# Group normalisation, self-attention over pixels, and two residual adds

A Trainium2 kernel in raw Bass, and a series of changes to it. Each change is traced through the code, then its result is given.

The kernel handles 4 images of 256 channels by 4096 pixels as 64 chunks of 256 output columns, each swept in 8 groups of 4 key tiles. The tensor engine forms scores in `S`, the scalar engine copies them to `SC` and takes exponentials, the vector engine keeps the column maxima and subtracts them, and gpsimd builds the low fp16 halves `PL` and the residual `RES`. `weigh` accumulates the value products and the denominator in one of two `O` pairs, which `divide`, `scale_output`, `turn_output` and `add_residual` turn into the stored chunk. Projections for the next image are slotted into the late chunks of an image and the first chunk of the next, and borrow the idle `O` pair. Every order between engines is a hand-written semaphore count.

## The reference

~~~python
import numpy as np
import jax
import jax.numpy as jnp
def _softmax(x, axis=-1):
    return jax.nn.softmax(x, axis=axis)
def _gelu(x):
    return jax.nn.gelu(x, approximate=True)
def _silu(x):
    return jax.nn.silu(x)
def _sigmoid(x):
    return jax.nn.sigmoid(x)
def _layernorm(x, axis=-1, eps=1e-5):
    m = jnp.mean(x, axis=axis, keepdims=True)
    v = jnp.var(x, axis=axis, keepdims=True)
    return (x - m) / jnp.sqrt(v + eps)
def _scatter_add(tgt, idx, src, axis=0):
    return tgt.at[idx].add(src)
def _segment_sum(src, seg, n):
    return jax.ops.segment_sum(src, seg, n)
kernel_name = 'mk_conv_preact_d1_conv_nchw256_61aab5'
def setup_inputs(seed: int = 0):
    np.random.seed(seed)
    _w = jnp.asarray
    def _rec_inputs():
        import jax
        import jax.numpy as jnp
        _gk = jax.random.key(seed)
        x = -0.0002928 + 1 * jax.random.normal(jax.random.fold_in(_gk, 1), (4, 256, 64, 64), jnp.float32)
        return x
    x = _rec_inputs()
    def _L0_conv_setup():
        import jax, jax.numpy as jnp
        import numpy as np
        B, C, H, W = (4, 256, 64, 64)
        CQ = C // 4
        key = jax.random.key(seed)
        k1, k2, k3, k4, k5 = jax.random.split(key, 5)
        x = jax.random.normal(k1, (B, C, H, W), dtype=jnp.float32)
        Wq = jax.random.normal(k2, (CQ, C), dtype=jnp.float32) * (1.0 / np.sqrt(C))
        Wk = jax.random.normal(k3, (CQ, C), dtype=jnp.float32) * (1.0 / np.sqrt(C))
        Wv = jax.random.normal(k4, (C, C), dtype=jnp.float32) * (1.0 / np.sqrt(C))
        gamma = jax.random.normal(k5, (1,), dtype=jnp.float32)
        return {'x': x, 'Wq': Wq, 'Wk': Wk, 'Wv': Wv, 'gamma': gamma}
    _L0_conv_all = _L0_conv_setup()
    _L0_conv_in = {k: v for k, v in _L0_conv_all.items() if k in ('Wq', 'Wk', 'Wv', 'gamma', )}
    del _L0_conv_all
    return {
        "x": x,
        "L0_conv_Wq": _L0_conv_in["Wq"],
        "L0_conv_Wk": _L0_conv_in["Wk"],
        "L0_conv_Wv": _L0_conv_in["Wv"],
        "L0_conv_gamma": _L0_conv_in["gamma"],
    }
def reference(x, L0_conv_Wq, L0_conv_Wk, L0_conv_Wv, L0_conv_gamma):
    import jax
    import jax.numpy as jnp
    def _L0_conv_ref(x, Wq, Wk, Wv, gamma):
        import jax, jax.numpy as jnp
        import numpy as np
        B, C, H, W = (4, 256, 64, 64)
        CQ = C // 4
        size = x.shape
        xf = x.reshape(size[0], size[1], -1)
        f = jnp.einsum('qc,bcn->bqn', Wq, xf)
        g = jnp.einsum('qc,bcn->bqn', Wk, xf)
        h = jnp.einsum('vc,bcn->bvn', Wv, xf)
        scores = jnp.einsum('bqn,bqm->bnm', f, g)
        beta = jax.nn.softmax(scores, axis=1)
        o = jnp.einsum('bvn,bnm->bvm', h, beta)
        out = gamma[0] * o + xf
        return out.reshape(size)
    def _gn(v, G=32, eps=1e-5):
        B_, C_, H_, W_ = v.shape
        g = v.reshape(B_, G, C_ // G, H_, W_)
        m = jnp.mean(g, axis=(2, 3, 4), keepdims=True)
        s = jnp.var(g, axis=(2, 3, 4), keepdims=True)
        return ((g - m) / jnp.sqrt(s + eps)).reshape(v.shape)
    def _ln_c(v, eps=1e-6):
        m = jnp.mean(v, axis=1, keepdims=True)
        s = jnp.var(v, axis=1, keepdims=True)
        return (v - m) / jnp.sqrt(s + eps)
    def _ln_t(v, eps=1e-5):
        m = jnp.mean(v, axis=-1, keepdims=True)
        s = jnp.var(v, axis=-1, keepdims=True)
        return (v - m) / jnp.sqrt(s + eps)
    def _to_tokens(v):
        B_, C_, H_, W_ = v.shape
        return v.reshape(B_, C_, H_ * W_).transpose(0, 2, 1)
    def _from_tokens(t, like):
        B_, C_, H_, W_ = like.shape
        return t.transpose(0, 2, 1).reshape(B_, C_, H_, W_)
    x = x + _L0_conv_ref(_gn(x), L0_conv_Wq, L0_conv_Wk, L0_conv_Wv, L0_conv_gamma)
    return x
_drawn_inputs = setup_inputs
def setup_inputs(seed=0):
    import zlib
    import numpy as np
    out = dict(_drawn_inputs(seed))
    spreads = {}
    factors = {}
    for name, (base, spread) in spreads.items():
        noise = np.random.default_rng([zlib.crc32(name.encode()), seed]).standard_normal(out[name].shape)
        drawn = base * np.exp(spread * noise) if base else spread * noise
        out[name] = jnp.asarray(drawn.astype(out[name].dtype))
    for name, factor in factors.items():
        out[name] = (out[name] * factor).astype(out[name].dtype)
    return out
~~~

## The kernel

This version passes the check below.

~~~python
import concourse.bass as bass
from concourse import mybir
from contextlib import ExitStack
def groupnorm_attention(nc, x, wqT, wkT, wvT, gamma, out):
    f32, f16, i32 = mybir.dt.float32, mybir.dt.float16, mybir.dt.int32
    ALU, ACT, AX = mybir.AluOpType, mybir.ActivationFunctionType, mybir.AxisListType
    BATCH, C, N = x.shape
    P = 128
    H = C // P
    CQ = wqT.shape[1]
    M = 256
    CPB = N // M
    K = BATCH * CPB
    T = N // P
    GT = 4
    G = T // GT
    GW = GT * M
    MB2 = M // P
    RING = 4
    FGW = 512
    NFG = N // FGW
    NPC = 4
    PC = N // NPC
    VW = C + 2 + C
    VL0 = C + 2
    GN = 8
    NG = 32 // GN
    EPS = 1e-5
    SHIFT = 8.0
    RSQRT_GUESS = 0x5F3759DF
    COEF = 22
    COEF_VAR = 10
    SUB_LEAD = 4
    EXP_LEAD = 3
    FG_FIRST = CPB - 3
    V_FIRST = CPB - 1
    STAT_FIRST = 1
    VARS_AT = 5
    ROOTS_AT = 6
    NORM_FIRST = 7
    assert 2 * CQ == P and C == H * P and G == NFG == 8 and MB2 == 2 and CPB == 16
    FG_AT = {(FG_FIRST, 3 + i): i for i in range(5)} | {(FG_FIRST + 1, 3 + i): 5 + i for i in range(3)}
    V_AT = {(V_FIRST, 3 + i): i for i in range(4)}
    V_LATE = {(0, 3 + i): 4 + i for i in range(4)}
    xv = x.rearrange("b (h p) n -> b p h n", p=P)
    ov = out.rearrange("b (h p) n -> b p h n", p=P)
    with ExitStack() as ctx:
        def sb(name, shape, dt):
            return ctx.enter_context(nc.sbuf_tensor(name, shape, dt))
        def sem(name):
            return ctx.enter_context(nc.semaphore(name))
        F1 = sb("F1", [P, N], f16)
        G1 = sb("G1", [P, N], f16)
        GL = sb("GL", [P, N], f16)
        V = sb("V", [P, T * VW], f16)
        XH = sb("XH", [P, H, N], f16)
        XL = sb("XL", [P, H, N], f16)
        wqk = sb("wqk", [P, H, P], f32)
        wv = sb("wv", [P, H, C], f32)
        wqkh = sb("wqkh", [P, H, P], f16)
        wqkl = sb("wqkl", [P, H, P], f16)
        wvh = sb("wvh", [P, H, C], f16)
        wvl = sb("wvl", [P, H, C], f16)
        gam = sb("gam", [P, 1], f32)
        ident = sb("ident", [P, P], f32)
        SC = sb("SC", [P, 2 * T * M], f32)
        x0 = SC[:, T * M:2 * T * M].rearrange("p (h n) -> p h n", h=H)
        PH = sb("PH", [P, RING, GW], f16)
        PL = sb("PL", [P, RING, GW], f16)
        OSB = sb("OSB", [P, MB2, C], f32)
        RES = sb("RES", [P, 2, H, M], f32)
        xin = sb("xin", [P, H, PC], f32)
        xres = sb("xres", [P, H, M], f32)
        MX = sb("MX", [P, 2 * M], f32)
        mxc = sb("mxc", [P, MB2], f32)
        rden = sb("rden", [P, MB2], f32)
        stats = sb("stats", [P, H, NPC * 2, 6], f32)
        mv = sb("mv", [P, H, 2], f32)
        cm = sb("cm", [P, 32], f32)
        cv = sb("cv", [P, 32], f32)
        tm = sb("tm", [P, NG, GN], f32)
        tv = sb("tv", [P, NG, GN], f32)
        gmean = sb("gmean", [P, NG], f32)
        gvar = sb("gvar", [P, NG], f32)
        gr = sb("gr", [P, NG], f32)
        gt = sb("gt", [P, NG], f32)
        bm = sb("bm", [P, NG, GN], f32)
        br = sb("br", [P, NG, GN], f32)
        nmean = sb("nmean", [P, 32], f32)
        nrstd = sb("nrstd", [P, 32], f32)
        rscale = sb("rscale", [P, 2, H], f32)
        rbias = sb("rbias", [P, 2, H], f32)
        O = ctx.enter_context(nc.psum_tensor("O", [P, 2, MB2, 512], f32))
        S = ctx.enter_context(nc.psum_tensor("S", [P, GW], f32))
        XM = ctx.enter_context(nc.psum_tensor("XM", [P, 512], f32))
        MB = ctx.enter_context(nc.psum_tensor("MB", [P, 512], f32))
        w_in = sem("w_in")
        x0_in = [sem(f"x0_in{i}") for i in range(NPC)]
        xin_in = sem("xin_in")
        xres_in = sem("xres_in")
        out_stored = [sem("out_stored0"), sem("out_stored1")]
        consts = sem("consts")
        w_split = sem("w_split")
        w_hi = sem("w_hi")
        xin_read = sem("xin_read")
        x0_measured = sem("x0_measured")
        coef_step = sem("coef_step")
        coefs_ready = sem("coefs_ready")
        res_coefs = sem("res_coefs")
        xn_ready = sem("xn_ready")
        xh_ready = sem("xh_ready")
        xl_ready = [sem("xl_ready0"), sem("xl_ready1")]
        fg_ready = sem("fg_ready")
        fg_hi = sem("fg_hi")
        fg_done = sem("fg_done")
        v_ready = sem("v_ready")
        v_hi = sem("v_hi")
        v_done = sem("v_done")
        s_ready = sem("s_ready")
        s_stored = sem("s_stored")
        s_maxed = sem("s_maxed")
        mx_turned = sem("mx_turned")
        mxc_ready = sem("mxc_ready")
        mb_ready = sem("mb_ready")
        sub_ready = sem("sub_ready")
        exp_done = sem("exp_done")
        pl_ready = sem("pl_ready")
        weighed = sem("weighed")
        rden_ready = sem("rden_ready")
        osb_ready = sem("osb_ready")
        ot_ready = sem("ot_ready")
        res_ready = sem("res_ready")
        out_ready = sem("out_ready")
        block = ctx.enter_context(nc.Block())
        def sc(s):
            k, g = divmod(s, G)
            first = (k % 2) * T * M + g * GW
            return SC[:, first:first + GW]
        def piece(p):
            return slice(p * PC, (p + 1) * PC)
        def late_values(k, g):
            b, j = divmod(k, CPB)
            if (j, g) in V_AT and b + 1 < BATCH:
                return (b + 1) * G + V_AT[j, g]
            if (j, g) in V_LATE and b > 0:
                return b * G + V_LATE[j, g]
            return None
        def next_fg(k, g):
            b, j = divmod(k, CPB)
            if (j, g) in FG_AT and b + 1 < BATCH:
                return (b + 1) * NFG + FG_AT[j, g]
            return None
        @block.sync
        def _(sp):
            for q in range(NPC):
                sp.dma_start(x0[:, :, piece(q)], xv[0, :, :, piece(q)]).then_inc(x0_in[q], 16)
            sp.dma_start(wqk[:, :, 0:CQ], wqT.rearrange("(h p) q -> p h q", p=P)).then_inc(w_in, 16)
            sp.dma_start(wqk[:, :, CQ:P], wkT.rearrange("(h p) q -> p h q", p=P)).then_inc(w_in, 16)
            sp.dma_start(wv[:, :, :], wvT.rearrange("(h p) v -> p h v", p=P)).then_inc(w_in, 16)
            sp.dma_start(gam[:, :], gamma).then_inc(w_in, 16)
            def residual_input(k):
                b, j = divmod(k, CPB)
                sp.dma_start(xres[:, :, :], xv[b, :, :, j * M:(j + 1) * M]).then_inc(xres_in, 16)
            def store(k):
                b, j = divmod(k, CPB)
                sp.wait_ge(out_ready, k + 1)
                sp.dma_start(ov[b, :, :, j * M:(j + 1) * M], RES[:, k % 2, :, :]).then_inc(out_stored[k % 2], 16)
            def load(b, p):
                sp.dma_start(xin[:, :, :], xv[b, :, :, piece(p)]).then_inc(xin_in, 16)
            residual_input(0)
            for k in range(K):
                b, j = divmod(k, CPB)
                if k > 0:
                    store(k - 1)
                if k + 1 < K:
                    sp.wait_ge(res_ready, k + 1)
                    residual_input(k + 1)
                if b + 1 < BATCH:
                    p = j - STAT_FIRST + 1
                    if 0 <= p < NPC:
                        if p > 0:
                            sp.wait_ge(xin_read, b * NPC + p)
                        elif b > 0:
                            sp.wait_ge(xl_ready[1], NPC * (b + 1))
                            sp.wait_ge(xl_ready[0], NPC * (b + 1))
                        load(b + 1, p)
                    p = j - NORM_FIRST + 1
                    if j == STAT_FIRST + NPC - 1:
                        sp.wait_ge(xin_read, (b + 1) * NPC)
                        load(b + 1, 0)
                    elif 0 < p < NPC:
                        sp.wait_ge(xl_ready[1], NPC * (b + 1) + p)
                        load(b + 1, p)
            store(K - 1)
            for parity in range(2):
                sp.wait_ge(out_stored[parity], 16 * K // 2)
        @block.gpsimd
        def _(pool):
            pool.memset(V[:, :].rearrange("p (t w) -> p t w", w=VW)[:, :, C:C + 1], 1.0).then_inc(consts, 1)
            pool.memset(ident[:, :], 0.0).then_inc(consts, 1)
            pool.wait_ge(consts, 2)
            pool.affine_select(out=ident[:, :], in_=ident[:, :], compare_op=ALU.not_equal, fill=1.0,
                               base=0, pattern=[[-1, P]], channel_multiplier=1).then_inc(consts, 1)
            for q in range(NPC):
                pool.wait_ge(xh_ready, 2 * q + 2)
                pool.tensor_tensor(XL[:, 1, piece(q)], x0[:, 1, piece(q)], XH[:, 1, piece(q)],
                                   ALU.subtract).then_inc(xl_ready[1], 1)
            def low_weights(s):
                pool.wait_ge(exp_done, s + 1)
                pool.tensor_tensor(PL[:, s % RING, :], sc(s), PH[:, s % RING, :], ALU.subtract).then_inc(pl_ready, 1)
            def residual(k):
                b = k // CPB
                pool.wait_ge(res_coefs, b + 1)
                pool.wait_ge(xres_in, 16 * (k + 1))
                if k >= 2:
                    pool.wait_ge(out_stored[k % 2], 16 * (k // 2))
                for h in range(H):
                    r = pool.tensor_scalar(RES[:, k % 2, h, :], xres[:, h, :], rscale[:, b % 2, h:h + 1],
                                           rbias[:, b % 2, h:h + 1], ALU.mult, ALU.add)
                r.then_inc(res_ready, 1)
            def low_input(b, p):
                for h in range(H):
                    pool.wait_ge(xh_ready, 2 * (NPC * b + p) + h + 1)
                    pool.tensor_tensor(XL[:, h, piece(p)], xin[:, h, :], XH[:, h, piece(p)],
                                       ALU.subtract).then_inc(xl_ready[h], 1)
            for s in range(EXP_LEAD):
                low_weights(s)
            for n in range(K * G):
                k, g = divmod(n, G)
                b, j = divmod(k, CPB)
                if n + EXP_LEAD < K * G:
                    low_weights(n + EXP_LEAD)
                if g == 4:
                    residual(k)
                if g == 6 and b + 1 < BATCH and NORM_FIRST <= j < NORM_FIRST + NPC:
                    low_input(b + 1, j - NORM_FIRST)
        @block.tensor
        def _(pe):
            mm = nc.tensor.matmul
            def project_fg(u, o):
                b, i = divmod(u, NFG)
                for h in range(H):
                    pe.wait_ge(xl_ready[h], b * NPC + i // 2 + 1)
                n = slice(i * FGW, (i + 1) * FGW)
                for h in range(H):
                    mm(o, wqkh[:, h, :], XH[:, h, n], start=h == 0, stop=False)
                    mm(o, wqkl[:, h, :], XH[:, h, n], start=False, stop=False)
                    m = mm(o, wqkh[:, h, :], XL[:, h, n], start=False, stop=h == H - 1)
                m.then_inc(fg_ready, 1)
            def project_v(u, pair):
                g = u % G
                for i in range(GT):
                    t = g * GT + i
                    o = O[:, pair, i // 2, (i % 2) * C:(i % 2 + 1) * C]
                    for h in range(H):
                        xh, xl = XH[:, h, t * P:(t + 1) * P], XL[:, h, t * P:(t + 1) * P]
                        mm(o, xh, wvh[:, h, :], start=h == 0, stop=False)
                        mm(o, xh, wvl[:, h, :], start=False, stop=False)
                        m = mm(o, xl, wvh[:, h, :], start=False, stop=h == H - 1)
                m.then_inc(v_ready, 1)
            def scores(q):
                k, g = divmod(q, G)
                cols = slice((k % CPB) * M, (k % CPB + 1) * M)
                if q > 0:
                    pe.wait_ge(s_stored, q)
                for i in range(GT):
                    f = F1[:, (g * GT + i) * P:(g * GT + i + 1) * P]
                    mm(S[:, i * M:(i + 1) * M], f, G1[:, cols], start=True, stop=False)
                    m = mm(S[:, i * M:(i + 1) * M], f, GL[:, cols], start=False, stop=True)
                m.then_inc(s_ready, 1)
            def weigh(n):
                k, g = divmod(n, G)
                pe.wait_ge(pl_ready, n + 1)
                for i in range(GT):
                    t = g * GT + i
                    vh = V[:, t * VW:t * VW + C + 1]
                    vl = V[:, t * VW + VL0:t * VW + VL0 + C]
                    for m in range(MB2):
                        o = O[:, k % 2, m, :]
                        cols = slice(i * M + m * P, i * M + (m + 1) * P)
                        mm(o[:, 0:C + 1], PH[:, n % RING, cols], vh, start=t == 0, stop=False)
                        mm(o[:, 0:C], PH[:, n % RING, cols], vl, start=False, stop=False)
                        w = mm(o[:, 0:C + 1], PL[:, n % RING, cols], vh, start=False, stop=t == T - 1)
                w.then_inc(weighed, 1)
            def turn_maxima(c, bank):
                pe.wait_ge(s_maxed, 2 * G * (c + 1))
                for m in range(MB2):
                    for half in range(2):
                        r = nc.tensor.transpose(bank[:, m * M + half * P:m * M + (half + 1) * P],
                                                MX[:, half * M + m * P:half * M + (m + 1) * P], ident[:, :])
                r.then_inc(mx_turned, 1)
            def spread_maxima(c):
                pe.wait_ge(mxc_ready, c + 1)
                if c > 0:
                    pe.wait_ge(sub_ready, c * G)
                for m in range(MB2):
                    r = nc.tensor.transpose(MB[:, m * P:(m + 1) * P], mxc[:, m:m + 1].to_broadcast([P, P]),
                                            ident[:, :])
                r.then_inc(mb_ready, 1)
            def turn_output(k):
                pe.wait_ge(osb_ready, MB2 * (k + 1))
                for h in range(H):
                    for m in range(MB2):
                        r = nc.tensor.transpose(O[:, k % 2, 0, h * M + m * P:h * M + (m + 1) * P],
                                                OSB[:, m, h * P:(h + 1) * P], ident[:, :])
                r.then_inc(ot_ready, 1)
            pe.wait_ge(consts, 3)
            pe.wait_ge(w_split, 2)
            for i in range(NFG + 3):
                if i < NFG:
                    if i >= 4:
                        pe.wait_ge(fg_done, i - 3)
                    project_fg(i, O[:, i // 2 % 2, i % 2, :])
                if i >= 3:
                    pe.wait_ge(fg_done, i - 2)
                    scores(i - 3)
            for g in range(G):
                scores(G + g)
                if g == 1:
                    turn_maxima(0, O[:, 0, 1, :])
                    pe.wait_ge(mxc_ready, 1)
                if g == 3:
                    spread_maxima(0)
                if g >= 2:
                    pe.wait_ge(v_done, g - 1 if g < G - 1 else g)
                project_v(g, (g + 1) % 2 if g < G - 1 else 1)
            for n in range(K * G):
                k, g = divmod(n, G)
                b = k // CPB
                if g == 4 and k + 1 < K:
                    spread_maxima(k + 1)
                if k + 2 < K:
                    nb, i = divmod(k + 2, CPB)
                    if i == 0:
                        pe.wait_ge(fg_done, nb * NFG + g + 1)
                    scores(n + 2 * G)
                if g == 2:
                    if k > 0:
                        turn_output(k - 1)
                    elif k == 0:
                        pe.wait_ge(v_done, G)
                    if k + 1 < K:
                        turn_maxima(k + 1, O[:, (k + 1) % 2, 1, :])
                u = next_fg(k, g)
                if u is not None:
                    pe.wait_ge(out_ready, k)
                    pe.wait_ge(mxc_ready, k + 2)
                    pe.wait_ge(fg_done, u - 1)
                    project_fg(u, O[:, (k + 1) % 2, u % 2, :])
                u = late_values(k, g)
                if u is not None:
                    pe.wait_ge(out_ready, k)
                    pe.wait_ge(mxc_ready, k + 2)
                    pe.wait_ge(v_done, u)
                    project_v(u, (k + 1) % 2)
                if g == 0:
                    if k >= 2:
                        pe.wait_ge(out_ready, k - 1)
                    pe.wait_ge(mxc_ready, k + 1)
                    if k % CPB in (FG_FIRST + 1, FG_FIRST + 2):
                        pe.wait_ge(fg_done, min(b + 1, BATCH - 1) * NFG + (5 if k % CPB == FG_FIRST + 1 else 8))
                if g == 0 and k % CPB == 0:
                    pe.wait_ge(v_done, b * G + len(V_AT) if b else G - 1)
                if g == 0 and k % CPB == 1:
                    pe.wait_ge(v_done, (b + 1) * G)
                if b > 0 and k % CPB == 0 and g >= len(V_AT):
                    pe.wait_ge(v_done, b * G + g + 1)
                weigh(n)
            turn_output(K - 1)
        @block.scalar
        def _(act):
            def store(q):
                act.wait_ge(s_ready, q + 1)
                if q >= 2 * G:
                    act.wait_ge(pl_ready, q - 2 * G + 1)
                nc.scalar.activation(sc(q), S[:, :], ACT.Copy).then_inc(s_stored, 1)
            def exps(s):
                act.wait_ge(sub_ready, s + 1)
                if s >= RING:
                    act.wait_ge(weighed, s - RING + 1)
                nc.scalar.activation(PH[:, s % RING, :], sc(s), ACT.Exp, bias=SHIFT)
                nc.scalar.activation(sc(s), sc(s), ACT.Exp, bias=SHIFT).then_inc(exp_done, 1)
            def round_fg(u, o):
                n = slice(u % NFG * FGW, (u % NFG + 1) * FGW)
                act.wait_ge(fg_ready, u + 1)
                nc.scalar.copy(F1[0:CQ, n], o[0:CQ, :])
                nc.scalar.copy(G1[CQ:P, n], o[CQ:P, :])
                nc.scalar.copy(G1[0:CQ, n], o[CQ:P, :]).then_inc(fg_hi, 1)
            def round_v(u, pair):
                first = u % G * GT * VW
                vh = V[:, first:first + GT * VW].rearrange("p (t w) -> p t w", w=VW)[:, :, 0:C]
                act.wait_ge(v_ready, u + 1)
                nc.scalar.copy(vh, O[:, pair, :, :].rearrange("p m (t c) -> p (m t) c", c=C)).then_inc(v_hi, 1)
            act.wait_ge(w_in, 64)
            nc.scalar.copy(wqkh[:, :, :], wqk[:, :, :])
            nc.scalar.copy(wvh[:, :, :], wv[:, :, :]).then_inc(w_hi, 1)
            for q in range(NPC):
                act.wait_ge(xn_ready, q + 1)
                for h in range(H):
                    nc.scalar.copy(XH[:, h, piece(q)], x0[:, h, piece(q)]).then_inc(xh_ready, 1)
            for i in range(NFG + 3):
                if i < NFG:
                    round_fg(i, O[:, i // 2 % 2, i % 2, :])
                if i >= 3:
                    store(i - 3)
            for g in range(G):
                if g == 0:
                    for h in range(H):
                        act.wait_ge(xl_ready[h], NPC)
                store(G + g)
                round_v(g, (g + 1) % 2 if g < G - 1 else 1)
                if g >= G - EXP_LEAD:
                    exps(g - G + EXP_LEAD)
            for n in range(K * G):
                k, g = divmod(n, G)
                b, j = divmod(k, CPB)
                if k + 2 < K:
                    store(n + 2 * G)
                u = next_fg(k, g)
                if u is not None:
                    round_fg(u, O[:, (k + 1) % 2, u % 2, :])
                u = late_values(k, g)
                if u is not None:
                    round_v(u, (k + 1) % 2)
                if n + EXP_LEAD < K * G:
                    exps(n + EXP_LEAD)
                if g == 6 and b + 1 < BATCH and NORM_FIRST <= j < NORM_FIRST + NPC:
                    p = j - NORM_FIRST
                    act.wait_ge(xn_ready, (b + 1) * NPC + p + 1)
                    for h in range(H):
                        nc.scalar.copy(XH[:, h, piece(p)], xin[:, h, :]).then_inc(xh_ready, 1)
        @block.vector
        def _(dve):
            ve = nc.vector
            def stepper(n, before):
                done = [before]
                def step(ins):
                    done[0] += 1
                    ins.then_inc(coef_step, 1)
                    dve.wait_ge(coef_step, n * COEF + done[0])
                return step, done
            def group_variances(n):
                step, done = stepper(n, 0)
                for h in range(H):
                    last = ve.bn_aggr(mv[:, h, :], stats[:, h, :, :].rearrange("p a b -> p (a b)"))
                step(last)
                ve.tensor_copy(cm[:, 0:H], mv[:, :, 0])
                step(ve.tensor_copy(cv[:, 0:H], mv[:, :, 1]))
                flat = "p a b -> p (a b)"
                ve.transpose(tm[:, :, :].rearrange(flat), cm[:, :])
                step(ve.transpose(tv[:, :, :].rearrange(flat), cv[:, :]))
                step(ve.tensor_reduce(gmean[:, :], tm[:, :, :], axis=AX.X, op=ALU.add))
                step(ve.tensor_scalar(gmean[:, :], gmean[:, :], 1.0 / GN, None, ALU.mult))
                spread = gmean[:, :].unsqueeze(2).to_broadcast([P, NG, GN])
                ve.tensor_copy(bm[:, :, :], spread)
                step(ve.tensor_tensor(tm[:, :, :], tm[:, :, :], spread, ALU.subtract))
                step(ve.tensor_tensor(tm[:, :, :], tm[:, :, :], tm[:, :, :], ALU.mult))
                step(ve.tensor_tensor(tv[:, :, :], tv[:, :, :], tm[:, :, :], ALU.add))
                step(ve.tensor_reduce(gvar[:, :], tv[:, :, :], axis=AX.X, op=ALU.add))
                step(ve.tensor_scalar(gvar[:, :], gvar[:, :], 1.0 / GN, EPS, ALU.mult, ALU.add))
                assert done[0] == COEF_VAR
            def inverse_roots(n):
                step, done = stepper(n, COEF_VAR)
                flat = "p a b -> p (a b)"
                step(ve.tensor_scalar(gt[:, :].bitcast(i32), gvar[:, :].bitcast(i32), 1, None,
                                      ALU.logical_shift_right))
                step(ve.tensor_scalar(gr[:, :].bitcast(i32), gt[:, :].bitcast(i32), -1.0, float(RSQRT_GUESS),
                                      ALU.mult, ALU.add))
                for _ in range(3):
                    step(ve.scalar_tensor_tensor(gt[:, :], gr[:, :], -0.5, gr[:, :], ALU.mult, ALU.mult))
                    step(ve.tensor_tensor(gt[:, :], gt[:, :], gvar[:, :], ALU.mult))
                    step(ve.scalar_tensor_tensor(gr[:, :], gt[:, :], 1.5, gr[:, :], ALU.add, ALU.mult))
                ve.transpose(nmean[:, :], bm[:, :, :].rearrange(flat))
                step(ve.tensor_copy(br[:, :, :], gr[:, :].unsqueeze(2).to_broadcast([P, NG, GN])))
                assert done[0] == COEF
                ve.transpose(nrstd[:, :], br[:, :, :].rearrange(flat)).then_inc(coefs_ready, 1)
                dve.wait_ge(coefs_ready, n + 1)
                ve.tensor_scalar(rscale[:, n % 2, :], nrstd[:, 0:H], 1.0, None, ALU.add)
                ve.scalar_tensor_tensor(rbias[:, n % 2, :], nmean[:, 0:H], -1.0, nrstd[:, 0:H],
                                        ALU.mult, ALU.mult).then_inc(res_coefs, 1)
            def normalise(buf, h):
                return ve.tensor_scalar(buf, buf, nmean[:, h:h + 1], nrstd[:, h:h + 1], ALU.subtract, ALU.mult)
            def maximum(q, half):
                g = q % G
                part = sc(q)[:, half * 2 * M:(half + 1) * 2 * M]
                if half == 0:
                    dve.wait_ge(s_stored, q + 1)
                if q > 0 or half > 0:
                    dve.wait_ge(s_maxed, 2 * q + half)
                if g == 0 and half == 0:
                    ve.tensor_copy(XM[:, :], part).then_inc(s_maxed, 1)
                    return
                if g == G - 1 and half == 1:
                    if q >= 2 * G:
                        dve.wait_ge(mx_turned, q // G)
                    ve.tensor_tensor(MX[:, :], part, XM[:, :], ALU.max).then_inc(s_maxed, 1)
                else:
                    ve.tensor_tensor(XM[:, :], part, XM[:, :], ALU.max).then_inc(s_maxed, 1)
            def column_maxima(c, bank):
                dve.wait_ge(mx_turned, c + 1)
                if c > 0:
                    dve.wait_ge(mb_ready, c)
                ve.tensor_reduce(mxc[:, :], bank.rearrange("p (m n) -> p m n", m=MB2), axis=AX.X,
                                 op=ALU.max).then_inc(mxc_ready, 1)
            def subtract(s):
                k = s // G
                dve.wait_ge(mb_ready, k + 1)
                tile = sc(s).rearrange("p (i m) -> p i m", i=GT)
                ve.tensor_tensor(tile, tile, MB[:, 0:M].unsqueeze(1).to_broadcast([P, GT, M]),
                                 ALU.subtract).then_inc(sub_ready, 1)
            def low_fg(u, o):
                n = slice(u % NFG * FGW, (u % NFG + 1) * FGW)
                dve.wait_ge(fg_hi, u + 1)
                ve.tensor_tensor(F1[CQ:P, n], o[0:CQ, :], F1[0:CQ, n], ALU.subtract)
                ve.tensor_tensor(GL[0:CQ, n], o[CQ:P, :], G1[CQ:P, n], ALU.subtract)
                ve.tensor_tensor(GL[CQ:P, n], o[CQ:P, :], G1[CQ:P, n], ALU.subtract).then_inc(fg_done, 1)
            def low_v(u, pair):
                first = u % G * GT * VW
                group = V[:, first:first + GT * VW].rearrange("p (t w) -> p t w", w=VW)
                dve.wait_ge(v_hi, u + 1)
                ve.tensor_tensor(group[:, :, VL0:VL0 + C], O[:, pair, :, :].rearrange("p m (t c) -> p (m t) c", c=C),
                                 group[:, :, 0:C], ALU.subtract).then_inc(v_done, 1)
            def divide(k):
                dve.wait_ge(weighed, (k + 1) * G)
                ve.reciprocal(rden[:, :], O[:, k % 2, :, C]).then_inc(rden_ready, 1)
            def scale_output(k):
                dve.wait_ge(rden_ready, k + 1)
                if k > 0:
                    dve.wait_ge(ot_ready, k)
                for m in range(MB2):
                    ve.tensor_scalar(OSB[:, m, :], O[:, k % 2, m, 0:C], rden[:, m:m + 1], gam[:, :],
                                     ALU.mult, ALU.mult).then_inc(osb_ready, 1)
            def add_residual(k):
                dve.wait_ge(res_ready, k + 1)
                dve.wait_ge(ot_ready, k + 1)
                ve.tensor_tensor(RES[:, k % 2, :, :], O[:, k % 2, 0, :].rearrange("p (h m) -> p h m", h=H),
                                 RES[:, k % 2, :, :], ALU.add).then_inc(out_ready, 1)
            ve.memset(cm[:, :], 0.0)
            ve.memset(cv[:, :], 1.0)
            for q in range(NPC):
                dve.wait_ge(x0_in[q], 16)
                for a in range(2 * q, 2 * q + 2):
                    for h in range(H):
                        last = ve.bn_stats(stats[:, h, a, :], x0[:, h, a * 512:(a + 1) * 512])
            last.then_inc(x0_measured, 1)
            dve.wait_ge(x0_measured, 1)
            group_variances(0)
            inverse_roots(0)
            for q in range(NPC + 1):
                if q < NPC:
                    for h in range(H):
                        last = normalise(x0[:, h, piece(q)], h)
                    last.then_inc(xn_ready, 1)
                if q > 0:
                    dve.wait_ge(xh_ready, 2 * q)
                    ve.tensor_tensor(XL[:, 0, piece(q - 1)], x0[:, 0, piece(q - 1)], XH[:, 0, piece(q - 1)],
                                     ALU.subtract).then_inc(xl_ready[0], 1)
                if q == 0:
                    dve.wait_ge(w_hi, 1)
                    ve.tensor_tensor(wqkl[:, :, :], wqk[:, :, :], wqkh[:, :, :], ALU.subtract).then_inc(w_split, 1)
                    ve.tensor_tensor(wvl[:, :, :], wv[:, :, :], wvh[:, :, :], ALU.subtract).then_inc(w_split, 1)
            for i in range(NFG + 3):
                if i < NFG:
                    low_fg(i, O[:, i // 2 % 2, i % 2, :])
                if i >= 3:
                    maximum(i - 3, 0)
                    maximum(i - 3, 1)
            for g in range(G):
                if g == 1:
                    column_maxima(0, O[:, 0, 1, :])
                if g < G - 1:
                    maximum(G + g, 0)
                low_v(g, (g + 1) % 2 if g < G - 1 else 1)
                if g < G - 1:
                    maximum(G + g, 1)
                if g >= G - SUB_LEAD:
                    subtract(g - G + SUB_LEAD)
            for n in range(K * G):
                k, g = divmod(n, G)
                b, j = divmod(k, CPB)
                q = n + 2 * G - 1
                if q < K * G:
                    maximum(q, 0)
                if g == 0 and k > 0:
                    divide(k - 1)
                if n + SUB_LEAD < K * G:
                    subtract(n + SUB_LEAD)
                if g == 0 and k > 0:
                    scale_output(k - 1)
                if q < K * G:
                    maximum(q, 1)
                if g == 2:
                    if k + 1 < K:
                        column_maxima(k + 1, O[:, (k + 1) % 2, 1, :])
                    if k > 0:
                        add_residual(k - 1)
                u = next_fg(k, g)
                if u is not None:
                    low_fg(u, O[:, (k + 1) % 2, u % 2, :])
                u = late_values(k, g)
                if u is not None:
                    low_v(u, (k + 1) % 2)
                if g == 5 and b + 1 < BATCH:
                    if STAT_FIRST <= j < STAT_FIRST + NPC:
                        p = j - STAT_FIRST
                        dve.wait_ge(xin_in, 16 * (2 * NPC * b + p + 1))
                        for a in range(2):
                            for h in range(H):
                                last = ve.bn_stats(stats[:, h, 2 * p + a, :], xin[:, h, a * 512:(a + 1) * 512])
                        last.then_inc(xin_read, 1)
                    if j == VARS_AT:
                        dve.wait_ge(xin_read, (b + 1) * NPC)
                        group_variances(b + 1)
                    if j == ROOTS_AT:
                        inverse_roots(b + 1)
                    if NORM_FIRST <= j < NORM_FIRST + NPC:
                        p = j - NORM_FIRST
                        dve.wait_ge(xin_in, 16 * (2 * NPC * b + NPC + p + 1))
                        for h in range(H):
                            last = normalise(xin[:, h, :], h)
                        last.then_inc(xn_ready, 1)
            divide(K - 1)
            scale_output(K - 1)
            add_residual(K - 1)
def kernel(**inputs):
    import numpy as np
    import concourse.bacc as bacc
    from concourse.bass_utils import run_bass_kernel_spmd
    f32 = mybir.dt.float32
    x = np.ascontiguousarray(inputs["x"])
    b, c, hh, ww = x.shape
    arrays = {
        "x": x.reshape(b, c, hh * ww),
        "wqT": np.ascontiguousarray(np.transpose(inputs["L0_conv_Wq"])),
        "wkT": np.ascontiguousarray(np.transpose(inputs["L0_conv_Wk"])),
        "wvT": np.ascontiguousarray(np.transpose(inputs["L0_conv_Wv"])),
        "gamma": np.ascontiguousarray(np.broadcast_to(np.asarray(inputs["L0_conv_gamma"]).reshape(1, 1), (128, 1))),
    }
    nc = bacc.Bacc("TRN2", target_bir_lowering=False, num_devices=1)
    args = [nc.dram_tensor(n, a.shape, f32, kind="ExternalInput").ap() for n, a in arrays.items()]
    out = nc.dram_tensor("out", (b, c, hh * ww), f32, kind="ExternalOutput").ap()
    groupnorm_attention(nc, *args, out)
    r = run_bass_kernel_spmd(nc, [arrays], core_ids=[0])
    return r.results[0]["out"].reshape(b, c, hh, ww)
~~~

## The check

Each version is built for the chip and then run in the instruction-level simulator with its race detector on. The run must end, and the outputs must be finite and agree with the reference within bounds. A version can fail by a data race (a PSUM bank conflict among them), a semaphore race, a deadlock, NaN or inf, wrong values, a read of memory that it has not written, or a refusal by the build. The simulator fills memory that was never written with NaN and refuses most reads of bytes that still belong to an earlier tile.

## Change 1, to the kernel above

~~~diff
--- before.py
+++ after.py
@@ -98,7 +98,7 @@
         x0_in = [sem(f"x0_in{i}") for i in range(NPC)]
         xin_in = sem("xin_in")
         xres_in = sem("xres_in")
-        out_stored = [sem("out_stored0"), sem("out_stored1")]
+        out_stored = sem("out_stored")
         consts = sem("consts")
         w_split = sem("w_split")
         w_hi = sem("w_hi")
@@ -164,7 +164,7 @@
             def store(k):
                 b, j = divmod(k, CPB)
                 sp.wait_ge(out_ready, k + 1)
-                sp.dma_start(ov[b, :, :, j * M:(j + 1) * M], RES[:, k % 2, :, :]).then_inc(out_stored[k % 2], 16)
+                sp.dma_start(ov[b, :, :, j * M:(j + 1) * M], RES[:, k % 2, :, :]).then_inc(out_stored, 16)
             def load(b, p):
                 sp.dma_start(xin[:, :, :], xv[b, :, :, piece(p)]).then_inc(xin_in, 16)
             residual_input(0)
@@ -192,8 +192,7 @@
                         sp.wait_ge(xl_ready[1], NPC * (b + 1) + p)
                         load(b + 1, p)
             store(K - 1)
-            for parity in range(2):
-                sp.wait_ge(out_stored[parity], 16 * K // 2)
+            sp.wait_ge(out_stored, 16 * K)
         @block.gpsimd
         def _(pool):
             pool.memset(V[:, :].rearrange("p (t w) -> p t w", w=VW)[:, :, C:C + 1], 1.0).then_inc(consts, 1)
@@ -213,7 +212,7 @@
                 pool.wait_ge(res_coefs, b + 1)
                 pool.wait_ge(xres_in, 16 * (k + 1))
                 if k >= 2:
-                    pool.wait_ge(out_stored[k % 2], 16 * (k // 2))
+                    pool.wait_ge(out_stored, 16 * (k - 1))
                 for h in range(H):
                     r = pool.tensor_scalar(RES[:, k % 2, h, :], xres[:, h, :], rscale[:, b % 2, h:h + 1],
                                            rbias[:, b % 2, h:h + 1], ALU.mult, ALU.add)
@@ -490,6 +489,7 @@
                 if g == 0 and half == 0:
                     ve.tensor_copy(XM[:, :], part).then_inc(s_maxed, 1)
                     return
+                dve.wait_ge(s_maxed, 2 * q + half)
                 if g == G - 1 and half == 1:
                     if q >= 2 * G:
                         dve.wait_ge(mx_turned, q // G)
~~~

The change replaces the two per-parity `out_stored` semaphores with one counted across all stores, and repeats the `s_maxed` wait inside `maximum`. Two things are to be checked: whether `out_stored` at `16 * (k - 1)` in `residual(k)` can be reached only once `store(k - 2)` has fully landed, and whether the `2 * q + half` increments that the repeated `s_maxed` wait asks for all come from earlier `maximum` calls.

On SP's trip for chunk k-1 the store of chunk k-2 is issued first; then, behind `sp.wait_ge(res_ready, k + 1)`, on that trip a wait for k, comes `residual_input` for chunk k. Both span 128 partitions and so use all 16 engines. The Trainium skill's "DMA: Bandwidth & Descriptors" has each ring consumed in order and each engine's increment land after every earlier write of that engine. Only one `residual_input` is in flight, because the next waits for the `residual` that awaited the last. So `xres_in` at `16 * (k + 1)` means chunk k-2 has landed on all 16 engines, its increments included. `residual(k)` takes that wait before the one on `out_stored`, so early counts from `store(k - 1)` cannot stand in. SP's last wait is met by 64 stores of 16.

All three branches of `maximum` end in `.then_inc(s_maxed, 1)`, the early return among them. Calls run with q ascending from 0 to 511, half 0 before half 1, so `2 * q + half` increments belong to earlier calls. The repeated wait asks for a count already awaited a few lines above, and nothing lowers it.

Verdict: it passes the check.

Result: the version passed the check.

## Change 2, to the kernel above

This one passes the check and is taken as given; a later change starts from it.

~~~diff
--- before.py
+++ after.py
@@ -25,6 +25,8 @@
     VL0 = C + 2
     GN = 8
     NG = 32 // GN
+    QP = 32
+    NQ = P // QP
     EPS = 1e-5
     SHIFT = 8.0
     RSQRT_GUESS = 0x5F3759DF
@@ -68,6 +70,8 @@
         PH = sb("PH", [P, RING, GW], f16)
         PL = sb("PL", [P, RING, GW], f16)
         OSB = sb("OSB", [P, MB2, C], f32)
+        OT = sb("OT", [P, H, MB2, NQ, QP], f32)
+        ATT = sb("ATT", [P, H, MB2, NQ, QP], f32)
         RES = sb("RES", [P, 2, H, M], f32)
         xin = sb("xin", [P, H, PC], f32)
         xres = sb("xres", [P, H, M], f32)
@@ -129,6 +133,8 @@
         rden_ready = sem("rden_ready")
         osb_ready = sem("osb_ready")
         ot_ready = sem("ot_ready")
+        osb_turned = sem("osb_turned")
+        att_in = [sem(f"att_in{i}") for i in range(NQ)]
         res_ready = sem("res_ready")
         out_ready = sem("out_ready")
         block = ctx.enter_context(nc.Block())
~~~

## Change 3, to the kernel above

~~~diff
--- before.py
+++ after.py
@@ -349,7 +349,7 @@
                     project_fg(u, O[:, (k + 1) % 2, u % 2, :])
                 u = late_values(k, g)
                 if u is not None:
-                    pe.wait_ge(out_ready, k)
+                    pe.wait_ge(osb_ready, MB2 * k)
                     pe.wait_ge(mxc_ready, k + 2)
                     pe.wait_ge(v_done, u)
                     project_v(u, (k + 1) % 2)
~~~

The change makes the tensor engine wait on `osb_ready` instead of `out_ready` before the `project_v` calls that `late_values` selects. Two things are to be checked: whether `osb_ready` at `MB2 * k` implies that `scale_output(k - 1)` has read both banks of its `O` pair, and whether the first such `project_v`, at `g == 3`, is ordered after `add_residual(k - 1)` reads bank 0 of that pair.

`scale_output(k - 1)` reads `O[:, k % 2, m, 0:C]` of its own chunk for m = 0 and 1 and raises `osb_ready` once for each, so chunks 0 to k-1 give `MB2 * k` increments. At that count both banks of the pair have been read by `scale_output`, and the first place holds.

`turn_output(k - 1)` then writes transposes back into bank 0 of that pair, and `add_residual(k - 1)` reads them there. The first late projection is at k = 15, `g == 3`: u = 8, pair 0, and its first matmul writes bank 0. Its waits are `osb_ready` at 30, `mxc_ready` at 17 and `v_done` at 8. The prologue already brought `v_done` to 8. `mxc_ready` reaches 17 with `column_maxima(16)`, which the vector engine issues at `g == 2` immediately before `add_residual(14)`. `scores(139)` and the preceding `weigh` need no vector work that comes after `column_maxima(16)`.

No wait therefore covers the read of `O[:, 0, 0, :]` by `add_residual(14)`. The matmul can use that bank during the read, which collides on the chip, or overwrite the transposes first.

Verdict: it fails with a data race.

Result: the version failed with a data race.

~~~text
PsumBankConflict: PSUM bank conflict (core 0): PE WRITE(O) and the earlier DVE READ(O) both use PSUM bank 0, partitions 0-31, and nothing orders them: the earlier instruction is DVE instruction #652 and engine PE is only synchronized with DVE instructions through #651. Two engines may not access one 2048-byte PSUM bank within the same 32-partition quadrant at the same time, reads included and whether or not their bytes overlap (here partitions 0-127 on DVE and 0-127 on PE): the bank is one single-ported RAM per partition and the hardware does not arbitrate. On trn2 the NEFF runs to completion and NRT reports TRAINIUM_NC_ERROR_TYPE_PSUM_COLLISION (NRT_EXEC_COMPLETED_WITH_ERR, code 1004), a colliding read can return corrupted data and a colliding Activation or DVE write is mostly dropped; measured for every pairing of a PE write, an Activation read or write and a DVE read or write in one block, clean across quadrants and across banks. Order the two with a semaphore wait, or put them on different banks. (neuron-cc's scheduler fences such pairs, in a pass concourse does not run; Tile serializes the accesses to each PSUM bank.)
[cut]
~~~

## Change 4, on top of change 2

~~~diff
--- before.py
+++ after.py
@@ -137,6 +137,7 @@
         att_in = [sem(f"att_in{i}") for i in range(NQ)]
         res_ready = sem("res_ready")
         out_ready = sem("out_ready")
+        last_ready = sem("last_ready")
         block = ctx.enter_context(nc.Block())
         def sc(s):
             k, g = divmod(s, G)
@@ -169,14 +170,26 @@
                 sp.dma_start(xres[:, :, :], xv[b, :, :, j * M:(j + 1) * M]).then_inc(xres_in, 16)
             def store(k):
                 b, j = divmod(k, CPB)
-                sp.wait_ge(out_ready, k + 1)
+                if k == K - 1:
+                    sp.wait_ge(last_ready, 1)
+                else:
+                    sp.wait_ge(out_ready, k + 1)
                 sp.dma_start(ov[b, :, :, j * M:(j + 1) * M], RES[:, k % 2, :, :]).then_inc(out_stored[k % 2], 16)
+            def regroup(k):
+                sp.wait_ge(osb_turned, k + 1)
+                if k > 0:
+                    sp.wait_ge(out_ready, k)
+                for q in range(NQ):
+                    for i in range(NQ):
+                        sp.dma_start(ATT[q * QP:(q + 1) * QP, :, :, i, :],
+                                     OT[i * QP:(i + 1) * QP, :, :, q, :]).then_inc(att_in[q], 16)
             def load(b, p):
                 sp.dma_start(xin[:, :, :], xv[b, :, :, piece(p)]).then_inc(xin_in, 16)
             residual_input(0)
             for k in range(K):
                 b, j = divmod(k, CPB)
                 if k > 0:
+                    regroup(k - 1)
                     store(k - 1)
                 if k + 1 < K:
                     sp.wait_ge(res_ready, k + 1)
@@ -224,6 +237,13 @@
                     r = pool.tensor_scalar(RES[:, k % 2, h, :], xres[:, h, :], rscale[:, b % 2, h:h + 1],
                                            rbias[:, b % 2, h:h + 1], ALU.mult, ALU.add)
                 r.then_inc(res_ready, 1)
+            def add_attention(k):
+                for q in range(NQ):
+                    pool.wait_ge(att_in[q], 16 * NQ * (k + 1))
+                pool.wait_ge(res_ready, k + 1)
+                flat = "p h m q n -> p (h m q n)"
+                r = RES[:, k % 2, :, :].rearrange("p h n -> p (h n)")
+                pool.tensor_tensor(r, r, ATT[:, :, :, :, :].rearrange(flat), ALU.add).then_inc(out_ready, 1)
             def low_input(b, p):
                 for h in range(H):
                     pool.wait_ge(xh_ready, 2 * (NPC * b + p) + h + 1)
@@ -238,6 +258,8 @@
                     low_weights(n + EXP_LEAD)
                 if g == 4:
                     residual(k)
+                if g == 5 and k > 0:
+                    add_attention(k - 1)
                 if g == 6 and b + 1 < BATCH and NORM_FIRST <= j < NORM_FIRST + NPC:
                     low_input(b + 1, j - NORM_FIRST)
         @block.tensor
@@ -341,27 +363,25 @@
                         pe.wait_ge(fg_done, nb * NFG + g + 1)
                     scores(n + 2 * G)
                 if g == 2:
-                    if k > 0:
-                        turn_output(k - 1)
-                    elif k == 0:
+                    if k == 0:
                         pe.wait_ge(v_done, G)
                     if k + 1 < K:
                         turn_maxima(k + 1, O[:, (k + 1) % 2, 1, :])
                 u = next_fg(k, g)
                 if u is not None:
-                    pe.wait_ge(out_ready, k)
+                    pe.wait_ge(osb_ready, MB2 * k)
                     pe.wait_ge(mxc_ready, k + 2)
                     pe.wait_ge(fg_done, u - 1)
                     project_fg(u, O[:, (k + 1) % 2, u % 2, :])
                 u = late_values(k, g)
                 if u is not None:
-                    pe.wait_ge(out_ready, k)
+                    pe.wait_ge(osb_ready, MB2 * k)
                     pe.wait_ge(mxc_ready, k + 2)
                     pe.wait_ge(v_done, u)
                     project_v(u, (k + 1) % 2)
                 if g == 0:
                     if k >= 2:
-                        pe.wait_ge(out_ready, k - 1)
+                        pe.wait_ge(osb_ready, MB2 * (k - 1))
                     pe.wait_ge(mxc_ready, k + 1)
                     if k % CPB in (FG_FIRST + 1, FG_FIRST + 2):
                         pe.wait_ge(fg_done, min(b + 1, BATCH - 1) * NFG + (5 if k % CPB == FG_FIRST + 1 else 8))
@@ -532,15 +552,22 @@
             def scale_output(k):
                 dve.wait_ge(rden_ready, k + 1)
                 if k > 0:
-                    dve.wait_ge(ot_ready, k)
+                    dve.wait_ge(osb_turned, k)
                 for m in range(MB2):
                     ve.tensor_scalar(OSB[:, m, :], O[:, k % 2, m, 0:C], rden[:, m:m + 1], gam[:, :],
                                      ALU.mult, ALU.mult).then_inc(osb_ready, 1)
+            def turn_blocks(k):
+                dve.wait_ge(osb_ready, MB2 * (k + 1))
+                if k > 0:
+                    for q in range(NQ):
+                        dve.wait_ge(att_in[q], 16 * NQ * k)
+                ve.transpose(OT[:, :, :, :, :].rearrange("p h m q n -> p h m (q n)"),
+                             OSB[:, :, :].rearrange("p m (h c) -> p h m c", h=H)).then_inc(osb_turned, 1)
             def add_residual(k):
                 dve.wait_ge(res_ready, k + 1)
-                dve.wait_ge(ot_ready, k + 1)
+                dve.wait_ge(ot_ready, 1)
                 ve.tensor_tensor(RES[:, k % 2, :, :], O[:, k % 2, 0, :].rearrange("p (h m) -> p h m", h=H),
-                                 RES[:, k % 2, :, :], ALU.add).then_inc(out_ready, 1)
+                                 RES[:, k % 2, :, :], ALU.add).then_inc(last_ready, 1)
             ve.memset(cm[:, :], 0.0)
             ve.memset(cv[:, :], 1.0)
             for q in range(NPC):
@@ -595,11 +622,10 @@
                     scale_output(k - 1)
                 if q < K * G:
                     maximum(q, 1)
-                if g == 2:
-                    if k + 1 < K:
-                        column_maxima(k + 1, O[:, (k + 1) % 2, 1, :])
-                    if k > 0:
-                        add_residual(k - 1)
+                if g == 1 and k > 0:
+                    turn_blocks(k - 1)
+                if g == 2 and k + 1 < K:
+                    column_maxima(k + 1, O[:, (k + 1) % 2, 1, :])
                 u = next_fg(k, g)
                 if u is not None:
                     low_fg(u, O[:, (k + 1) % 2, u % 2, :])
~~~

The change turns all but the last output chunk through `OT` and `ATT`, adds them on gpsimd, and signals the last chunk through `last_ready`. Two things are to be checked: whether `turn_maxima` and `project_fg` write an `O` pair only after `scale_output(k - 1)` has read it, and whether the waits on `out_ready`, `att_in` and `osb_turned` order every reuse of `ATT`, `OT` and `OSB` without a cycle.

`add_residual` now runs only for chunk 63, so in chunk k `scale_output(k - 1)` is the last to read chunk k-1's output from its `O` pair. `turn_maxima(k + 1, ...)` waits for `s_maxed` at 16(k+2), raised by `maximum(8k+15, 1)`, which follows `scale_output(k - 1)` in the vector queue; the Trainium skill's PSUM page makes that queue a strict FIFO. `project_fg` waits for `osb_ready` at `MB2 * k`, both banks read. The pair is free for both.

`scale_output(k)` rewrites `OSB` after `osb_turned` at k. `turn_blocks(k)` rewrites `OT` after each `att_in[q]` reaches 64k, four 16-count DMAs per chunk. `regroup(k)` rewrites `ATT` after `out_ready` at k, raised only by gpsimd, while the last chunk uses `last_ready`. In chunk k gpsimd runs `residual(k)` at `g == 4`, then `add_attention(k - 1)`, which needs `regroup(k - 1)`. That needs `turn_blocks(k - 1)` at `g == 1` and `add_attention(k - 2)`, an earlier gpsimd trip; `scale_output(k - 1)` needs weights through `low_weights(8k-1)`, issued at n = 8k-4. SP issues `residual_input(k)` behind `store(k - 2)`, which needs `add_attention(k - 2)`, also an earlier trip. Each of these dependences points backwards, so no circle closes.

Verdict: it passes the check.

Result: the version passed the check.
